# A change to a kernel

A Trainium2 kernel in Tile for eight cores. Each change is traced through the code before it is run; then its result is given, and at the end why.

## The inputs

From the reference program:

~~~python
kernel_name = 'mk_xattn_ffn_d1_seqx_r8_16c7c4'
~~~

The reference program's inputs, by name, type and shape, before any split over the cores:

~~~text
x: bfloat16 [4, 256, 256]
ctx_1024: bfloat16 [4, 256, 128]
L0_xattn_in_proj_w: bfloat16 [256, 128]
L0_xattn_conv_w: bfloat16 [256, 1, 4]
L0_xattn_conv_b: bfloat16 [256]
L0_xattn_x_proj_w: bfloat16 [40, 256]
L0_xattn_dt_proj_w: bfloat16 [256, 8]
L0_xattn_dt_proj_b: bfloat16 [256]
L0_xattn_A_log: bfloat16 [256, 16]
L0_xattn_D: bfloat16 [256]
L0_ffn_gate_w: bfloat16 [256, 16]
L0_ffn_expert_bias: bfloat16 [16]
L0_ffn_shared_gate_w: bfloat16 [256, 128]
L0_ffn_shared_up_w: bfloat16 [256, 128]
L0_ffn_shared_down_w: bfloat16 [128, 256]
L0_ffn_experts_gate_up: bfloat16 [16, 256, 256]
L0_ffn_experts_down: bfloat16 [16, 128, 256]
~~~

## The kernel

This version passes the check below.

~~~python
from concourse import bass, mybir
from concourse.libnrt import get_dma_mask_from_physical, PhysicalAddress, logical_to_physical_core_id
BF = mybir.dt.bfloat16
F32 = mybir.dt.float32
AF = mybir.ActivationFunctionType
OP = mybir.AluOpType
EN = mybir.EngineType
def input_shard_spec():
    b = ("core_a", "core_b")
    return {
        "x": (b, "hbm", None),
        "ctx_1024": (b, None, None),
        "L0_xattn_dt_proj_w": ("hbm", None),
        "L0_xattn_dt_proj_b": ("hbm",),
        "L0_xattn_A_log": ("hbm", None),
        "L0_xattn_D": ("hbm",),
    }
def _phys(rank_on_chip, arm):
    first = arm.logical - arm.logical % 8
    return logical_to_physical_core_id(first + rank_on_chip, arm.node_id_4 & 1, trn_type="TRN2")
def kernel(tc, ins, outs):
    nc = tc.nc
    out = outs[0]
    V, S, T, G = nc.vector, nc.scalar, nc.tensor, nc.gpsimd
    w = {k[3:]: v for k, v in ins.items() if k.startswith("L0_")}
    order = {EN.PE, EN.Activation, EN.DVE, EN.Pool, EN.SP}
    with (
        tc.sbuf_pool(name="sb", bufs=1) as P,
        tc.sbuf_pool(name="rot", bufs=3) as R,
        tc.psum_pool(name="psb", bufs=6) as PB,
        tc.psum_pool(name="psa", bufs=1) as PA,
        tc.manual_schedule(engines=order),
    ):
        def bank(shape, dtype=F32):
            return PB.tile(shape, dtype, name="bank", tag="b")
        idt = P.tile([128, 128], BF, name="idt")
        G.memset(idt[:], 1.0)
        G.affine_select(out=idt[:], in_=idt[:], compare_op=OP.is_equal, fill=0.0, base=0,
                        pattern=[[-1, 128]], channel_multiplier=1)
        Xr = P.tile([128, 128], BF, name="Xr")
        G1 = P.tile([128, 256], BF, name="G1")
        GA = P.tile([128, 2, 256], BF, name="GA")
        GB = P.tile([128, 4, 256], BF, name="GB")
        junk = P.tile([128, 512], BF, name="junk")
        V.memset(junk[:], 0.0)
        V.memset(G1[:].bitcast(mybir.dt.uint32), 0)
        V.memset(GA[:].bitcast(mybir.dt.uint32), 0)
        V.memset(GB[:].bitcast(mybir.dt.uint32), 0)
        xin = P.tile([128, 2, 260], BF, name="xin")
        V.memset(xin[:, :, 0:3], 0.0)
        dA = P.tile([128, 3, 2, 256], F32, name="dA")
        V.memset(dA[:, :, :, 0:1], 0.0)
        def dummy(n, width=512):
            t = bank([128, 512])
            for _ in range(n):
                T.matmul(t[:, 0:width], lhsT=junk[:, 0:128], rhs=junk[:, 0:width], start=True, stop=True)
        cw = P.tile([128, 2, 4], BF, name="cw")
        inp = P.tile([128, 2, 128], BF, name="inp")
        ctx = P.tile([128, 2, 128], BF, name="ctx")
        xp = P.tile([40, 256], BF, name="xp")
        x = P.tile([128, 256], BF, name="x")
        dtw = P.tile([128, 8], BF, name="dtw")
        cb = P.tile([128, 2], BF, name="cb")
        dtb = P.tile([128, 1], BF, name="dtb")
        alog = P.tile([16, 128], BF, name="alog")
        dsk = P.tile([128, 1], BF, name="dsk")
        gw = P.tile([128, 2, 16], BF, name="gw")
        eb = P.tile([128, 16], BF, name="eb")
        wgu = P.tile([128, 17, 2, 256], BF, name="wgu")
        wdn = P.tile([128, 17, 256], BF, name="wdn")
        nc.sync.dma_start(ctx[:], ins["ctx_1024"].rearrange("o (p c) m -> p (o c) m", p=128))
        S.dma_start(inp[:], w["xattn_in_proj_w"].rearrange("(p c) m -> p c m", p=128))
        S.preload_act_table_set("silu_and_others")
        nc.sync.dma_start(cw[:], w["xattn_conv_w"].rearrange("(c p) o k -> p c (o k)", p=128))
        nc.sync.dma_start(xp[:], w["xattn_x_proj_w"][:, :])
        nc.sync.dma_start(dtw[:], w["xattn_dt_proj_w"][:, :])
        nc.sync.dma_start(cb[:], w["xattn_conv_b"].rearrange("(c p) -> p c", p=128), allow_slow_non_contiguous=True)
        nc.sync.dma_start(x[:], ins["x"].rearrange("o p d -> p (o d)"))
        nc.sync.dma_start(dtb[:], w["xattn_dt_proj_b"].rearrange("(p o) -> p o", o=1))
        nc.sync.dma_start(alog[:], w["xattn_A_log"].rearrange("(g e) n -> g (e n)", e=8))
        nc.sync.dma_start(dsk[:], w["xattn_D"].rearrange("(p o) -> p o", o=1))
        nc.sync.dma_start(gw[:], w["ffn_gate_w"].rearrange("(c p) e -> p c e", p=128))
        nc.sync.dma_start(eb[:], w["ffn_expert_bias"][:].partition_broadcast(128))
        nc.sync.dma_start(wgu[:, 16, :, 0:128], w["ffn_shared_gate_w"].rearrange("(c p) j -> p c j", p=128))
        nc.sync.dma_start(wgu[:, 16, :, 128:256], w["ffn_shared_up_w"].rearrange("(c p) j -> p c j", p=128))
        for e in range(0, 16, 4):
            nc.sync.dma_start(wgu[:, e:e + 4], w["ffn_experts_gate_up"][e:e + 4].rearrange("e (c p) j -> p e c j", p=128))
        nc.sync.dma_start(wdn[:, 16], w["ffn_shared_down_w"][:, :])
        for e in range(0, 16, 8):
            nc.sync.dma_start(wdn[:, e:e + 8], w["ffn_experts_down"][e:e + 8].rearrange("e p d -> p e d"))
        with tc.collective(replica_groups=[list(range(8))], shared_outs=[Xr[:], G1[:], GA[:], GB[:]], sems=4) as cc:
            s_x, s_1, s_a, s_b = cc.sems
            mh = P.tile([128, 1], F32, name="mh")
            G.memset(mh[:], -0.5)
            pid = V.partition_id()
            h = pid % 2
            idO = P.tile([128, 2, 128], BF, name="idO")
            idR = P.tile([128, 2, 128], BF, name="idR")
            V.memset(idO[:], 0.0)
            V.memset(idR[:], 0.0)
            V.tensor_copy(idO[:, bass.ds(h, 1)], idt[:].unsqueeze(1))
            V.tensor_copy(idR[:, bass.ds(1 - h, 1)], idt[:].unsqueeze(1))
            MO = P.tile([128, 2, 128], BF, name="MO")
            V.tensor_scalar(MO[:], idO[:], -1.0 / 256.0, None, OP.add)
            MR = P.tile([128, 2, 128], BF, name="MR")
            V.tensor_scalar(MR[:], idR[:], -1.0 / 256.0, None, OP.add)
            oth = bass.ds((1 - h) * 128, 128)
            own = bass.ds(h * 128, 128)
            dg = P.tile([128, 2, 4, 128], BF, name="dg")
            G.tensor_tensor(dg[:, 1], idt[:].unsqueeze(1).to_broadcast([128, 4, 128]),
                            cw[:, 1].unsqueeze(2).to_broadcast([128, 4, 128]), OP.mult)
            rep = P.tile([128, 16 * 8, 16], BF, name="rep")
            G.tensor_copy(rep[:], idt[:].unsqueeze(2).to_broadcast([128, 128, 16]))
            repf = rep[:].rearrange("p (g e) n -> p g (e n)", g=16)
            red = P.tile([128, 248], BF, name="red")
            G.memset(red[:], 1.0)
            G.affine_select(out=red[:], in_=red[:], compare_op=OP.is_ge, fill=0.0, base=16 * 120,
                            pattern=[[-16, 248]], channel_multiplier=1)
            G.affine_select(out=red[:], in_=red[:], compare_op=OP.is_ge, fill=0.0, base=-16 * 120 + 15,
                            pattern=[[16, 248]], channel_multiplier=-1)
            dD = P.tile([128, 128], BF, name="dD")
            G.tensor_tensor(dD[:], idt[:], dsk[:].to_broadcast([128, 128]), OP.mult)
            dummy(4)
            psc = bank([128, 256], BF)
            for j in range(2):
                T.transpose(psc[:, j * 128:(j + 1) * 128], ctx[:, j], idt[:])
            dummy(1, 128)
            psi = bank([128, 256], BF)
            for j in range(2):
                T.transpose(psi[:, j * 128:(j + 1) * 128], inp[:, j], idt[:])
            cT = P.tile([128, 256], BF, name="cT")
            V.tensor_copy(cT[:], psc[:])
            iT = P.tile([128, 256], BF, name="iT")
            iTv, psv_ = iT[:].rearrange("m (p c) -> m p c", c=2), psi[:].rearrange("m (c p) -> m p c", c=2)
            S.copy(iTv[:, 0:64], psv_[:, 0:64])
            S.copy(iTv[:, 64:128], psv_[:, 64:128])
            cTv = cT[:].rearrange("m (c p) -> m p c", c=2)
            cwf = P.tile([128, 4], F32, name="cwf")
            V.tensor_copy(cwf[:], cw[:, 0])
            V.tensor_scalar(dg[:, 0, 0], idt[:], cwf[:, 0:1], None, OP.mult)
            V.tensor_scalar(dg[:, 0, 1], idt[:], cwf[:, 1:2], None, OP.mult)
            dummy(1)
            dummy(1, 128)
            pxi = []
            for c in range(2):
                pxi.append(bank([128, 256]))
                T.matmul(pxi[c][:], lhsT=iT[:, c * 128:(c + 1) * 128], rhs=cTv, start=True, stop=True)
            S.copy(xin[:, 0, 3:259], pxi[0][:])
            for k in range(2, 4):
                V.tensor_scalar(dg[:, 0, k], idt[:], cwf[:, k:k + 1], None, OP.mult)
            V.tensor_copy(xin[:, 1, 3:259], pxi[1][:])
            psd = bank([8, 128], BF)
            T.transpose(psd[:], dtw[:], idt[:])
            dtT = P.tile([8, 128], BF, name="dtT")
            S.copy(dtT[:], psd[:])
            psv = []
            for c in range(2):
                psv.append(bank([128, 256]))
                for k in range(4):
                    T.matmul(psv[c][:], lhsT=dg[:, c, k], rhs=xin[:, c, k:k + 256], start=(k == 0), stop=(k == 3))
            st = P.tile([128, 6], F32, name="st")
            V.bn_stats(st[:], x[:])
            mv = P.tile([128, 2], F32, name="mv")
            V.bn_aggr(mv[:], st[:])
            zr = P.tile([128, 5], F32, name="zr")
            G.tensor_scalar(zr[:, 0:1], mv[:, 1:2], 1e-5, None, OP.add)
            G.tensor_tensor(zr[:, 1:2], zr[:, 0:1], mh[:], OP.pow)
            G.tensor_tensor(zr[:, 2:3], zr[:, 1:2], mv[:, 0:1], OP.mult)
            G.tensor_scalar(zr[:, 3:5], zr[:, 1:3], -1.0, None, OP.mult)
            u = P.tile([128, 2, 256], BF, name="u")
            for c in range(2):
                S.activation(u[:, c], psv[c][:], AF.Silu, bias=cb[:, c:c + 1])
            S.preload_act_table_set("natural_log_exp_and_others")
            pxd = bank([128, 2, 128])
            for j in range(2):
                T.matmul(pxd[:, j], lhsT=xp[0:8, j * 128:(j + 1) * 128], rhs=dtT[:], start=True, stop=True)
            pst = bank([128, 2, 48], BF)
            for j in range(2):
                T.transpose(pst[:, j, 0:40], xp[:, j * 128:(j + 1) * 128], idt[0:40, 0:40])
            psl = bank([128, 16], BF)
            T.transpose(psl[:], alog[:], idt[0:16, 0:16])
            xdt = P.tile([128, 2, 128], BF, name="xdt")
            V.tensor_copy(xdt[:], pxd[:])
            xBC = P.tile([128, 2, 2, 8, 16], BF, name="xBC")
            for c in range(2):
                V.tensor_copy(xBC[:, c, 0], pst[:, c, 8:24].unsqueeze(1).to_broadcast([128, 8, 16]))
            psdt = bank([128, 256])
            for c in range(2):
                T.matmul(psdt[:], lhsT=xdt[:, c], rhs=u[:, c], start=(c == 0), stop=(c == 1))
            psBC = [bank([128, 256]) for _ in range(2)]
            def mmBC(i):
                for c in range(2):
                    T.matmul(psBC[i][:], lhsT=xBC[:, c, i].rearrange("p e n -> p (e n)"), rhs=u[:, c],
                             start=(c == 0), stop=(c == 1))
            mmBC(0)
            warm = PA.tile([128, 512], F32, name="warm", tag="res")
            for c in range(2):
                T.matmul(warm[:, 0:128], lhsT=junk[:, 0:128], rhs=junk[:, 0:128], start=True, stop=True)
            mn = P.tile([128, 256], F32, name="mn")
            V.tensor_scalar(mn[:], psdt[:], dtb[:], 40.0, OP.add, OP.min)
            al = P.tile([128, 16], F32, name="al")
            V.tensor_copy(al[:], psl[:])
            vb = P.tile([128, 256], BF, name="vb")
            V.tensor_scalar(vb[:], psdt[:], dtb[:], None, OP.add)
            for c in range(2):
                V.tensor_copy(xBC[:, c, 1], pst[:, c, 24:40].unsqueeze(1).to_broadcast([128, 8, 16]))
            mmBC(1)
            uo = u[:, bass.ds(h, 1)].rearrange("p o l -> p (o l)")
            uown = P.tile([128, 256], BF, name="uown")
            V.tensor_copy(uown[:], uo)
            BC = P.tile([128, 2, 256], BF, name="BC")
            S.activation(mn[:], mn[:], AF.Exp)
            ea = P.tile([128, 16], F32, name="ea")
            S.activation(ea[:], al[:], AF.Exp)
            lnb = P.tile([128, 256], BF, name="lnb")
            S.activation(lnb[:], mn[:], AF.Ln, bias=1.0)
            dd = P.tile([128, 2, 256], BF, name="dd")
            V.tensor_tensor(dd[:, 0], vb[:], lnb[:], OP.max)
            for i in range(2):
                S.copy(BC[:, i], psBC[i][:])
            nA = P.tile([128, 16], F32, name="nA")
            V.tensor_scalar(nA[:], ea[:], -1.0, None, OP.mult)
            V.tensor_tensor(dd[:, 1], dd[:, 0], uown[:], OP.mult)
            one = P.tile([128, 2], F32, name="one")
            V.tensor_copy(one[:, 0:1], BC[:, 0, 0:1])
            xo = P.tile([128, 128], BF, name="xo")
            V.tensor_copy(xo[:], x[:, own])
            xr = P.tile([128, 128], BF, name="xr")
            V.tensor_copy(xr[:], x[:, oth])
            gwO = P.tile([128, 2, 16], BF, name="gwO")
            V.tensor_scalar(gwO[:, 0:1], gw[:, bass.ds(h, 1)], -0.5, None, OP.mult)
            V.tensor_scalar(gwO[:, 1:2], gw[:, bass.ds(1 - h, 1)], -0.5, None, OP.mult)
            Md = P.tile([128, 2, 128], BF, name="Md")
            G.memset(Md[:, 1], -1.0 / 256.0)
            G.tensor_scalar(Md[:, 0], idt[:], -1.0 / 256.0, None, OP.add)
            onb = P.tile([128, 128], BF, name="onb")
            G.memset(onb[:], 1.0)
            gwh = P.tile([128, 2, 16], BF, name="gwh")
            G.tensor_scalar(gwh[:], gw[:], -0.5, None, OP.mult)
            ebf = P.tile([128, 16], F32, name="ebf")
            G.tensor_scalar(ebf[:], eb[:], 2.0, None, OP.mult)
            py = [PA.tile([128, 128], F32, name="py", tag=tag) for tag in ("res", "acc")]
            prs, scs, bus, sts = {}, {}, {}, {}
            def both(i):
                return BC[:, i].unsqueeze(1).to_broadcast([128, 2, 256])
            def do_rep(q, which=(0, 1)):
                prs[q] = {i: bank([128, 2, 256]) for i in which}
                for i in which:
                    for j in range(2):
                        T.matmul(prs[q][i][:, j], lhsT=repf[:, 2 * q + j], rhs=dd[:, i], start=True, stop=True)
            durs = {}
            def do_dur(q):
                durs[q] = R.tile([128, 2, 256], BF, name="dur")
                S.copy(durs[q][:], prs[q][1][:])
            def do_bu(q):
                bus[q] = R.tile([128, 2, 256], BF, name="bu", bufs=4)
                G.tensor_tensor(bus[q][:], durs[q][:], both(0), OP.mult)
            def do_exp(q, js=(0, 1)):
                for j in js:
                    S.activation(dA[:, q % 3, j, 1:256], prs[q][0][:, j, 1:256], AF.Exp,
                                 scale=nA[:, 2 * q + j:2 * q + j + 1])
            def do_scan(q):
                sts[q] = R.tile([128, 2, 256], BF, name="st_", bufs=5)
                V.tensor_tensor_scan(sts[q][:].rearrange("p j l -> p (j l)"),
                                     dA[:, q % 3].rearrange("p j l -> p (j l)"),
                                     bus[q][:].rearrange("p j l -> p (j l)"), 0.0, OP.mult, OP.add)
            on_pool = (4, 5)
            halved = (6, 7)
            def do_c_half(q, k):
                if q not in scs:
                    scs[q] = R.tile([128, 2, 256], BF, name="sc_", bufs=5)
                at = (oth, own)[k]
                V.tensor_tensor(scs[q][:, :, k * 128:(k + 1) * 128], sts[q][:, :, at],
                                BC[:, 1, at].unsqueeze(1).to_broadcast([128, 2, 128]), OP.mult)
            def do_c(q):
                scs[q] = R.tile([128, 2, 256], BF, name="sc_", bufs=5)
                (G if q in on_pool else V).tensor_tensor(scs[q][:], sts[q][:], both(1), OP.mult)
            def do_red(q, which=(0, 1)):
                for k in which:
                    for j in range(2):
                        g = 2 * q + j
                        at = bass.ds(k * 128, 128) if q in halved else halves[k]
                        T.matmul(py[k][:], lhsT=red[:, 120 - 8 * g:248 - 8 * g],
                                 rhs=scs[q][:, j, at], start=False, stop=(q == 7 and j == 1))
            pdt, pdu = [], []
            def rep0(to, i, j):
                to.append(bank([128, 256]))
                T.matmul(to[j][:], lhsT=repf[:, j], rhs=dd[:, i], start=True, stop=True)
            rep0(pdt, 0, 0)
            rep0(pdt, 0, 1)
            rep0(pdu, 1, 0)
            prs[1] = {1: bank([128, 2, 256])}
            for j in range(2):
                T.matmul(prs[1][1][:, j], lhsT=repf[:, 2 + j], rhs=dd[:, 1], start=True, stop=True)
            rep0(pdu, 1, 1)
            prs[1][0] = bank([128, 2, 256])
            for j in range(2):
                T.matmul(prs[1][0][:, j], lhsT=repf[:, 2 + j], rhs=dd[:, 0], start=True, stop=True)
            tid = T.partition_id()
            th = tid % 2
            halves = (bass.ds((1 - th) * 128, 128), bass.ds(th * 128, 128))
            bus[0] = R.tile([128, 2, 256], BF, name="bu", bufs=4)
            sts[0] = R.tile([128, 2, 256], BF, name="st_", bufs=5)
            for j in range(2):
                S.activation(dA[:, 0, j, 1:256], pdt[j][:, 1:256], AF.Exp, scale=nA[:, j:j + 1])
            for j in range(2):
                V.tensor_tensor(bus[0][:, j], pdu[j][:], BC[:, 0], OP.mult)
            do_dur(1)
            do_bu(1)
            do_rep(2, (1, 0))
            do_exp(1)
            do_dur(2)
            do_bu(2)
            V.tensor_tensor_scan(sts[0][:, 0], dA[:, 0, 0], bus[0][:, 0], 0.0, OP.mult, OP.add)
            V.tensor_tensor_scan(sts[0][:, 1], dA[:, 0, 1], bus[0][:, 1], 0.0, OP.mult, OP.add)
            scs[0] = R.tile([128, 2, 256], BF, name="sc_", bufs=5)
            for j in range(2):
                V.tensor_tensor(scs[0][:, j], sts[0][:, j], BC[:, 1], OP.mult)
            for k in range(2):
                T.matmul(py[k][:], lhsT=dD[:], rhs=uown[:, halves[k]], start=True, stop=False)
            do_rep(3)
            xT = P.tile([128, 2, 128], BF, name="xT")
            cm = P.tile([128, 16], F32, name="cm")
            sz = P.tile([128, 256], F32, name="sz")
            ahead_du = {1: (3,), 2: (4, 5), 3: (6,), 4: (7,)}
            for q in range(1, 7):
                if q + 3 < 8:
                    do_rep(q + 3)
                do_exp(q + 1)
                for p in ahead_du.get(q, ()):
                    do_dur(p)
                    if p != 7:
                        do_bu(p)
                if q == 6:
                    psx = bank([128, 2, 128], BF)
                    for c in range(2):
                        T.transpose(psx[:, c], x[:, c * 128:(c + 1) * 128], idt[:])
                    S.preload_act_table_set("silu_and_others")
                    S.copy(xT[:], psx[:])
                    S.activation(sz[:], x[:], AF.Silu, scale=zr[:, 1:2], bias=zr[:, 4:5])
                if q > 4:
                    dummy(2)
                do_scan(q)
                if q == 5:
                    do_bu(7)
                if q > 1:
                    do_c(q - 1)
                if q > 1:
                    do_red(q - 2)
            dummy(1)
            do_scan(7)
            px = [bank([128, 128]) for _ in range(2)]
            for c in range(2):
                for k in range(2):
                    T.matmul(px[c][:], lhsT=Md[:, c ^ k], rhs=xT[:, k], start=(k == 0), stop=False)
            pl = bank([128, 16])
            for k in range(2):
                T.matmul(pl[:], lhsT=xT[:, k], rhs=gwh[:, k], start=(k == 0), stop=False)
            x1o = bank([128, 128])
            T.matmul(x1o[:], lhsT=idt[:], rhs=xo[:], start=True, stop=False)
            pcm = bank([128, 16])
            for c in range(2):
                T.matmul(pcm[:], lhsT=onb[:], rhs=gwO[:, c], start=(c == 0), stop=(c == 1))
            S.copy(cm[:], pcm[:])
            do_c_half(6, 0)
            do_c_half(7, 0)
            do_c_half(6, 1)
            do_c_half(7, 1)
            V.tensor_copy(one[:, 1:2], sz[:, 0:1])
            for q in (5, 6, 7):
                do_red(q, (0,))
            snd = P.tile([128, 128], BF, name="snd")
            V.tensor_tensor(snd[:], py[0][:], sz[:, oth], OP.mult)
            for q in (5, 6, 7):
                do_red(q, (1,))
            Xo = P.tile([128, 128], BF, name="Xo")
            V.tensor_tensor(Xo[:], py[1][:], sz[:, own], OP.mult)
            for arm in tc.SwitchCoreId([EN.Pool], n=512):
                me = arm.pa
                to = PhysicalAddress.from_phys(me.phys ^ 1)
                cc.remote_dma(Xr[:], snd[:], remote_sem=s_x, pid=to.pnc, routing_id=to.rid,
                              dma_engine_mask=get_dma_mask_from_physical(me.phys, to.phys))
            dummy(1)
            x1r = PA.tile([128, 128], F32, name="x1r", tag="res")
            T.matmul(x1r[:], lhsT=idt[:], rhs=xr[:], start=True, stop=False)
            T.matmul(x1o[:], lhsT=Xo[:], rhs=idt[:], start=False, stop=True)
            for c in range(2):
                T.matmul(px[c][:], lhsT=MO[:, c], rhs=Xo[:], start=False, stop=False)
            T.matmul(pl[:], lhsT=Xo[:], rhs=gwO[:, 0], start=False, stop=False)
            xs = P.tile([128, 256], F32, name="xs")
            st2 = P.tile([128, 2, 6], F32, name="st2")
            V.bn_stats(st2[:, 0], x1o[:])
            cc.wait_inc(s_x, 16, acquire=[Xr[:]])
            for c in range(2):
                T.matmul(px[c][:], lhsT=MR[:, c], rhs=Xr[:], start=False, stop=True)
            T.matmul(x1r[:], lhsT=Xr[:], rhs=idt[:], start=False, stop=True)
            T.matmul(pl[:], lhsT=Xr[:], rhs=gwO[:, 1], start=False, stop=True)
            xb = P.tile([128, 2, 128], BF, name="xb")
            S.copy(xb[:, 0], px[0][:])
            V.tensor_copy(xb[:, 1], px[1][:])
            V.bn_stats(st2[:, 1], x1r[:])
            mv2 = P.tile([128, 2], F32, name="mv2")
            V.bn_aggr(mv2[:], st2[:].rearrange("p a b -> p (a b)"))
            r = P.tile([128, 2], F32, name="r")
            V.tensor_scalar(r[:, 0:1], mv2[:, 1:2], 1e-5, None, OP.add)
            G.tensor_tensor(r[:, 1:2], r[:, 0:1], mh[:], OP.pow)
            rr = r[:, 1:2]
            nl = P.tile([128, 16], F32, name="nl")
            V.scalar_tensor_tensor(nl[:], cm[:], mv2[:, 0:1], pl[:], OP.mult, OP.subtract)
            sg = P.tile([128, 16], F32, name="sg")
            S.activation(sg[:], nl[:], AF.Tanh, scale=rr)
            sel = P.tile([128, 16], F32, name="sel")
            m8 = P.tile([128, 8], F32, name="m8")
            cbu = P.tile([128, 16], F32, name="cbu")
            cs = P.tile([128, 1], F32, name="cs")
            cr = P.tile([128, 16], F32, name="cr")
            dgc = P.tile([128, 17, 128], BF, name="dgc")
            sg2 = P.tile([128, 16], F32, name="sg2")
            V.tensor_copy(xs[:, own], x1o[:])
            V.tensor_copy(xs[:, oth], x1r[:])
            po = [PA.tile([128, 128], F32, name="po%d" % i, tag=t) for i, t in enumerate(("acc", "res"))]
            units = [[e, e + 1] for e in range(0, 16, 2)] + [[16]]
            NU = len(units)
            FT = (4, 5)
            pgs, sls, hss, hts, pds = {}, {}, {}, {}, {}
            rD = P.tile([128, 128], BF, name="rD")
            xn = P.tile([128, 2, 128], BF, name="xn")
            wf = P.tile([128, 16], F32, name="wf")
            fb = [bank([128, 512]) for _ in range(6)]
            bank_gu = {0: 0, 1: 1, 2: 2, 3: 4, 4: 5, 5: 0, 6: 1, 7: 2, 8: 3}
            bank_tr = {0: 3, 1: 4, 2: 0, 3: 4, 6: 0, 7: 2, 8: 4}
            bank_ft = {4: 5, 5: 1}
            def do_gu(i):
                es = units[i]
                n = len(es)
                pgs[i] = fb[bank_gu[i]][:].rearrange("p (k j) -> p k j", k=2)
                for c in range(2):
                    T.matmul(pgs[i][:, 0:n], lhsT=xb[:, c], rhs=wgu[:, es[0]:es[0] + n, c],
                             start=(c == 0), stop=(c == 1))
            def do_ft(i):
                pgs[i] = fb[bank_gu[i]][:].rearrange("p (a k j) -> p a k j", a=2, k=2)
                for part, src in ((1, xb), (0, xn)):
                    for k, e in enumerate(units[i]):
                        for c in range(2):
                            T.matmul(pgs[i][:, part, k], lhsT=wgu[:, e, c, part * 128:(part + 1) * 128],
                                     rhs=src[:, c], start=(c == 0), stop=(c == 1))
            def do_silu(i):
                n = len(units[i])
                sls[i] = R.tile([128, 2, 128], BF, name="sl", bufs=5)
                if i in FT:
                    S.activation(sls[i][:], pgs[i][:, 0], AF.Silu)
                else:
                    S.activation(sls[i][:, 0:n], pgs[i][:, 0:n, 0:128], AF.Silu, scale=rr)
            def do_mul(i):
                n = len(units[i])
                hss[i] = R.tile([128, 2, 128], BF, name="hs", bufs=9)
                up = pgs[i][:, 1] if i in FT else pgs[i][:, 0:n, 128:256]
                V.tensor_tensor(hss[i][:, 0:n], up, sls[i][:, 0:n], OP.mult)
            def do_tr(i):
                n = len(units[i])
                pt = fb[bank_tr[i]][:, 0:256].rearrange("p (k j) -> p k j", k=2)
                for k, e in enumerate(units[i]):
                    T.matmul(pt[:, k], lhsT=hss[i][:, k], rhs=dgc[:, e], start=True, stop=True)
                hts[i] = R.tile([128, 2, 128], BF, name="ht", bufs=6)
                S.copy(hts[i][:, 0:n], pt[:, 0:n])
            def do_down(i, cs_=(0, 1)):
                for k, e in enumerate(units[i]):
                    for c in cs_:
                        T.matmul(po[c][:], lhsT=hts[i][:, k], rhs=wdn[:, e, c * 128:(c + 1) * 128],
                                 start=(e == 0), stop=(e == 16))
            def do_down_ft(i):
                pds[i] = fb[bank_ft[i]][:].rearrange("p (k d) -> p k d", k=2)
                for k, e in enumerate(units[i]):
                    T.matmul(pds[i][:, k], lhsT=hss[i][:, k], rhs=wdn[:, e], start=True, stop=True)
            def do_acc(e):
                nonlocal acc
                nxt = R.tile([128, 256], F32, name="ac", bufs=3)
                V.scalar_tensor_tensor(nxt[:], pds[e // 2][:, e % 2], wf[:, e:e + 1], acc[:], OP.mult, OP.add)
                acc = nxt
            acc = xs
            for i in range(3):
                do_gu(i)
            for i in range(3):
                do_silu(i)
            V.tensor_scalar(rD[:], idt[:], rr, None, OP.mult)
            rB = fb[3][:, 0:128]
            T.matmul(rB, lhsT=onb[:], rhs=rD[:], start=True, stop=True)
            do_gu(3)
            do_silu(3)
            V.tensor_tensor(sel[:], sg[:], ebf[:], OP.add)
            V.tensor_scalar(sg2[:], sg[:], 0.5, 0.5, OP.mult, OP.add)
            V.max(m8[:], sel[:])
            V.tensor_tensor(xn[:], xb[:], rB.unsqueeze(1).to_broadcast([128, 2, 128]), OP.mult)
            do_ft(4)
            do_mul(0)
            V.scalar_tensor_tensor(cbu[:], sel[:], m8[:, 1:2], sg2[:], OP.is_ge, OP.mult, accum_out=cs[:])
            for e, n in ((0, 2), (2, 2), (4, 2), (6, 2), (13, 1), (14, 2)):
                G.tensor_tensor(dgc[:, e:e + n], idt[:].unsqueeze(1).to_broadcast([128, n, 128]),
                                cbu[:, e:e + n].unsqueeze(2).to_broadcast([128, n, 128]), OP.mult)
            do_silu(4)
            S.activation(dgc[:, 12], idt[:], AF.Copy, scale=cbu[:, 12:13])
            do_mul(1)
            V.tensor_scalar(cs[:], cs[:], 1e-20, None, OP.add)
            G.tensor_tensor(dgc[:, 16], idt[:], cs[:].to_broadcast([128, 128]), OP.mult)
            do_ft(5)
            do_silu(5)
            do_mul(2)
            V.reciprocal(cr[:, 0:1], cs[:])
            do_gu(6)
            do_mul(3)
            V.tensor_tensor(cr[:, 1:2], cr[:, 0:1], rr, OP.mult)
            do_silu(6)
            do_tr(0)
            do_mul(4)
            V.tensor_scalar(wf[:], cbu[:], cr[:, 1:2], None, OP.mult)
            do_mul(5)
            do_gu(7)
            do_silu(7)
            do_tr(1)
            do_mul(6)
            do_down_ft(4)
            do_acc(8)
            do_gu(8)
            do_tr(2)
            do_silu(8)
            do_mul(7)
            do_down_ft(5)
            do_acc(9)
            do_tr(3)
            do_mul(8)
            do_down(0)
            do_acc(10)
            do_tr(6)
            do_acc(11)
            do_down(1)
            do_tr(7)
            do_down(2)
            do_tr(8)
            do_down(3)
            for c in range(2):
                for i in (6, 7, 8):
                    do_down(i, (c,))
            ob = P.tile([128, 256], BF, name="ob")
            for c in range(2):
                cols = slice(c * 128, (c + 1) * 128)
                V.scalar_tensor_tensor(ob[:, cols], po[c][:], cr[:, 1:2], acc[:, cols], OP.mult, OP.add)
            outv = out.rearrange("b (h p) d -> p (b h) d", p=128)
            for arm in tc.SwitchCoreId([EN.Pool], n=512):
                me, r_ = arm.pa, arm.logical % 8
                zero = _phys(0, arm)
                if r_:
                    to = PhysicalAddress.from_phys(zero)
                    dst = G1[:] if r_ == 1 else GA[:, r_ - 2] if r_ < 4 else GB[:, r_ - 4]
                    for c in range(2):
                        cols = slice(c * 128, (c + 1) * 128)
                        cc.remote_dma(dst[:, cols], ob[:, cols],
                                      remote_sem=s_1 if r_ == 1 else s_a if r_ < 4 else s_b, pid=to.pnc, routing_id=to.rid,
                                      dma_engine_mask=get_dma_mask_from_physical(me.phys, to.phys))
                else:
                    for rk, sem, buf in ((range(1, 2), s_1, G1), (range(2, 4), s_a, GA), (range(4, 8), s_b, GB)):
                        total = sum(bin(get_dma_mask_from_physical(_phys(k, arm), me.phys)).count("1") for k in rk)
                        cc.wait_inc(sem, 2 * total, acquire=[buf[:]])
            S.dma_start(outv[:, 0], ob[:])
            S.dma_start(outv[:, 1], G1[:])
            S.dma_start(outv[:, 2:4], GA[:])
            nc.sync.dma_start(outv[:, 4:8], GB[:])
~~~

## The check

Each version is built for the chip and then run in the instruction-level simulator with its race detector on. The run must end, and the outputs must be finite and agree with the reference within bounds. A version can fail by a data race, a semaphore race, a deadlock, NaN or inf, wrong values, a read of memory that it has not written, or a refusal by the build. The simulator fills memory that was never written with NaN and refuses most reads of bytes that still belong to an earlier tile. Tile gives a tile its slot at its first write; tiles of one tag take their slots in the order in which the code first writes them, while other ready work may be reordered; a deadlock over slots is found when the kernel is built. The race detector takes semaphore waits and drains, with what follows from them, as order. Queue order serves between TensorE's matmuls and transposes, except in the row-tile case below; on another engine it does not order a compute instruction's write after an earlier compute instruction's read, whatever the distance. It also counts as data races, when nothing orders them, two engines on one PSUM bank and 32-partition quadrant, reads included; two matmuls from different row tiles of one tiling mode into one bank and quadrant; and two Pool instructions in which different Q7 cores both read or both write the same 16 partitions, the cores being counted from each operand's start partition. A wait on an engine's compute instruction covers its earlier compute instructions. Most reads of SBUF or PSUM bytes last written under another tensor's name are refused, padding included.

## Change 1, to the kernel above

~~~diff
--- before.py
+++ after.py
@@ -402,8 +402,7 @@
             mv2 = P.tile([128, 2], F32, name="mv2")
             V.bn_aggr(mv2[:], st2[:].rearrange("p a b -> p (a b)"))
             r = P.tile([128, 2], F32, name="r")
-            V.tensor_scalar(r[:, 0:1], mv2[:, 1:2], 1e-5, None, OP.add)
-            G.tensor_tensor(r[:, 1:2], r[:, 0:1], mh[:], OP.pow)
+            G.scalar_tensor_tensor(r[:, 1:2], mv2[:, 1:2], 1e-5, mh[:], OP.add, OP.pow)
             rr = r[:, 1:2]
             nl = P.tile([128, 16], F32, name="nl")
             V.scalar_tensor_tensor(nl[:], cm[:], mv2[:, 0:1], pl[:], OP.mult, OP.subtract)
~~~

### Trace

1. The diff has one hunk. It removes `V.tensor_scalar(r[:, 0:1], mv2[:, 1:2], 1e-5, None, OP.add)` and `G.tensor_tensor(r[:, 1:2], r[:, 0:1], mh[:], OP.pow)`. It adds `G.scalar_tensor_tensor(r[:, 1:2], mv2[:, 1:2], 1e-5, mh[:], OP.add, OP.pow)`. The buffers touched are `r` [128, 2], `mv2` [128, 2] and `mh` [128, 1], all F32 in pool `P`. No PSUM bank, explicit semaphore, tag or shape changes.

2. Arithmetic. The argument order matches the other calls, for example `V.scalar_tensor_tensor(nl[:], cm[:], mv2[:, 0:1], pl[:], OP.mult, OP.subtract)`: out, in0, scalar, in1, op0, op1. The new line therefore computes (var + 1e-5) pow mh. `G.memset(mh[:], -0.5)` makes that 1/sqrt(var + 1e-5), which is what the two removed lines produced. With var = 1.0 both forms give about 0.999995. The only possible change is the rounding of the intermediate sum, far below bf16 size. Wrong values do not follow from the formula.

3. Does any reader still need `r[:, 0:1]`? Later code takes only `rr = r[:, 1:2]`: `scale=rr` in the Tanh and Silu activations, the scalar of `rD`, and `V.tensor_tensor(cr[:, 1:2], cr[:, 0:1], rr, OP.mult)`. Column 0 is now never written and never read. The tile gets its slot at the write of column 1. No unwritten byte is read.

4. Who writes the new operand? `V.bn_aggr(mv2[:], ...)` writes both columns of `mv2`, and Pool now reads column 1. Previously Pool's input came from VectorE through `r`. This is an ordinary dependency through a named tile, so the wait is generated from the access history. `tc.manual_schedule(engines=order)` fixes issue order on the engines and does not remove that tracking. `mv2` has no later writer, so there is no write after the moved read. `r` has one writer, and its readers on ScalarE and VectorE wait on Pool as before.

5. Neighbours on Pool. Before the new line stands the `SwitchCoreId` block with `cc.remote_dma(Xr[:], snd[:], ...)`; after it comes the `dgc` loop. All operands start at partition 0 and span 128, so core k reads and writes only partitions 16k to 16k+15. `mh` was written on those same partitions by the same cores long before. No pair of Q7 cores meets on one group. On VectorE, `bn_aggr` is now followed by the `nl` instruction, which reads `mv2[:, 0:1]`; that dependency existed before and is still tracked.

6. Could a cycle arise? The chain was `bn_aggr` (V), add (V), pow (G), `sg` (S). It is now `bn_aggr` (V), add and pow (G), `sg` (S). Nothing before `bn_aggr` waits on `rr`. `cc.wait_inc(s_x, 16, acquire=[Xr[:]])` and its sender are untouched. No deadlock comes from the order.

7. Is the instruction legal on its engine? All operands lie in SBUF, so the bar on PSUM for GpSimd is respected. F32 starts at multiples of 4 bytes: `r[:, 1:2]` and `mv2[:, 1:2]` both begin 4 bytes into their tiles. The open question is the opcode with its operator pair. Every other `scalar_tensor_tensor` in the kernel runs on `V`: `nl`, `cbu`, `nxt` in `do_acc`, and `ob`. None uses `OP.pow`.

8. Following that question: on `G` the kernel uses `memset`, `affine_select`, `tensor_copy`, `tensor_scalar` and `tensor_tensor`. Power appears only in `G.tensor_tensor`, with a tensor exponent built for it. Even where everything was already on Pool, the code spends two instructions: `G.tensor_scalar(zr[:, 0:1], mv[:, 1:2], 1e-5, None, OP.add)`, then `G.tensor_tensor(zr[:, 1:2], zr[:, 0:1], mh[:], OP.pow)`. The Trainium skill, in its GPSIMD reference, describes each Pool opcode as needing its own entry in a software dispatcher, so having `tensor_tensor` with pow does not supply this fused opcode. The skill does not say whether the entry exists. The question stays open; it is the one new demand on the builder.

9. Weighing. Values, initialization, ordering and Q7 partitions all close. The remaining risk is a Pool `scalar_tensor_tensor` with add then pow, a form the passing code uses nowhere and avoids at `zr`. If it fails, it fails at build, ahead of any run. If it is accepted, nothing else stands in the way. The forecast leans to a refusal by the build, with substantial uncertainty because the printed lines do not settle the rule.

Verdict before the run: the build refuses it (chance of passing: 42 in 100).

### Result

The version was refused by the build.

~~~text
ValueError: I-1058: Engine Pool is invalid for TensorScalarPtr instruction. Must be DVE. A scalar_tensor_tensor runs only on the Vector engine (DVE), and the compiler refuses the program. Use nc.vector.scalar_tensor_tensor
~~~

## Trying a fix

Steps 7 to 9 already found this fault. I-1058 names Engine Pool and TensorScalarPtr: that is the added `G.scalar_tensor_tensor`, whose opcode "Must be DVE". To keep the add and the power on Pool, the repair has to use Pool opcodes that the kernel already builds, as `zr` does.

~~~diff
--- before.py
+++ after.py
@@ -403,5 +403,6 @@
             V.bn_aggr(mv2[:], st2[:].rearrange("p a b -> p (a b)"))
             r = P.tile([128, 2], F32, name="r")
-            G.scalar_tensor_tensor(r[:, 1:2], mv2[:, 1:2], 1e-5, mh[:], OP.add, OP.pow)
+            G.tensor_scalar(r[:, 0:1], mv2[:, 1:2], 1e-5, None, OP.add)
+            G.tensor_tensor(r[:, 1:2], r[:, 0:1], mh[:], OP.pow)
             rr = r[:, 1:2]
             nl = P.tile([128, 16], F32, name="nl")
~~~

Both lines repeat the opcode, operator, dtype and shape forms of `zr[:, 0:1]` and `zr[:, 1:2]`, which build on Pool. VectorE still loses its add, though the fusion is given up. The new pair on Pool is a write and a read of `r[:, 0:1]`; Tile tracks it, and each Q7 core stays on its own 16 partitions. No tile is added and the values match the original. Little risk remains. Chance of passing: 96 in 100.

The patched version passed the check.

The run confirms that the pair on Pool builds and passes; it was not run on a chip. The patch cures the refusal. It gives up the fusion, so two instructions again form the value, and keeps only the move of the add off VectorE. In the cause, "has to use Pool opcodes that the kernel already builds" is too strong: the message bars `scalar_tensor_tensor` on Pool, and untried Pool forms stay open.

## Why change 1 failed

The deciding rule comes from the message: a `scalar_tensor_tensor` is accepted on the Vector engine alone. The objection is to the instruction on that engine; it names neither operators, dtypes nor operands.

Before the change the add stood on `V.tensor_scalar` and the power on `G.tensor_tensor`, each an instruction that its engine accepts.

The trace in hindsight. Steps 7 and 8 decided it: the open question was the opcode on Pool, and all other uses stand on `V`. The cause was right, but reached as a suspicion, since step 8 leaned on the absence of such a call and left the rule open. The result settles that doubt. Step 9's "a Pool `scalar_tensor_tensor` with add then pow" is narrower than the message, which refuses the instruction whatever its operators. Step 7's "None uses `OP.pow`" is true but did not bear on the refusal. The failing version was never simulated, so its run tested none of steps 2 to 6. The patched version did run, with Pool reading `mv2` directly and column 0 of `r` written again; its pass agrees with what those steps say of values, the `mv2` dependency and order, but does not test the fused form.

To carry over. When a change fuses two instructions into a `scalar_tensor_tensor`, check first that the engine accepts that instruction: the build takes it on the Vector engine only, even where Pool accepts `tensor_scalar` and `tensor_tensor` with the same operators.
